# A change to a kernel

A Trainium2 kernel in raw Bass. Each change is traced through the code before it is run; then its result is given, and at the end why.

## The inputs

From the reference program:

~~~python
kernel_name = 'mk_gnn_resnorm_d4_gnn_r32_0c81b4'
~~~

The reference program's inputs, by name, type and shape:

~~~text
x: float32 [3125, 64]
src: int32 [103125]
dst: int32 [103125]
edge_attr_16: float32 [103125, 16]
edge_attr_64: float32 [103125, 64]
L0_gnn_W_node: float32 [64, 64]
L0_gnn_W_edge: float32 [16, 4]
L0_gnn_attn_src: float32 [4, 16]
L0_gnn_attn_dst: float32 [4, 16]
L0_gnn_ln_gamma: float32 [64]
L0_gnn_ln_beta: float32 [64]
L2_gnn_msg_W: float32 [3, 128, 64]
L2_gnn_msg_b: float32 [3, 64]
L2_gnn_agg_W: float32 [3, 128, 64]
L2_gnn_agg_b: float32 [3, 64]
L2_gnn_edge_W: float32 [2, 192, 64]
L2_gnn_edge_b: float32 [2, 64]
~~~

## The kernel

This version passes the check below. Parts that the changes do not touch are left out, as marked.

~~~python
import concourse.bass as bass
from concourse import mybir
from contextlib import ExitStack
F32, BF16, F16, I32 = mybir.dt.float32, mybir.dt.bfloat16, mybir.dt.float16, mybir.dt.int32
ALU = mybir.AluOpType
ACT = mybir.ActivationFunctionType
AX = mybir.AxisListType
P = 128
J = 4
CH = P * J
W = 24
JW = J * W
LAG = 2
D = 64
# ... lines 15 to 19 left out
        self.NB = -(-(n + W - 1) // P)
# ... lines 21 to 28 left out
def later(t, ring):
    return not (isinstance(t, int) and t < ring)
def pipeline(eng, n, stages, ring=4, windows=None):
    def turn(i, q0):
        if windows and q0 == 0:
            windows.load(i)
        for lag, step in stages:
# ... lines 36 to 38 left out
            if isinstance(i, int):
# ... lines 40 to 52 left out
class WindowBases:
    def __init__(self, nc, eng_type, S, G, ring):
        self.nc, self.eng_type, self.S, self.G, self.ring = nc, eng_type, S, G, ring
        self.place = 0
    def load(self, i):
        first, count = self.ring * (i - 1), 2 * self.ring
        if isinstance(i, int):
# ... lines 60 to 79 left out
        self.eng, self.sem, self.n = eng, sem, 0
# ... lines 81 to 84 left out
def phase_semaphores(nc, ctx, tag=""):
    taken = []
    def sem(name):
        taken.append(nc.alloc_semaphore(name=name + tag))
        return taken[-1]
    def close():
        nc.clear_and_free_semaphores(taken)
# ... lines 92 to 96 left out
def setup_phase(nc, S, G, x, src, dst, copies):
    TB = -(-S.T // P)
    with ExitStack() as ctx:
        sb = lambda name, shape, dt: ctx.enter_context(nc.sbuf_tensor(name, shape, dt))
        sem = phase_semaphores(nc, ctx)
# ... lines 102 to 114 left out
        ident_z, ident_ok, iotas, turned, moved, vch, cols_ok, topped, base_ok, spread = (
            sem(n) for n in ("ident_z", "ident_ok", "iotas", "turned", "moved", "vch", "cols_ok", "topped", "base_ok", "spread"))
        last = S.TF - (TB - 1) * P
        with nc.Block() as block:
# ... lines 119 to 136 left out
            def _(pool):
                pool.memset(G.ident[:, :], 0.0).then_inc(ident_z, 1)
# ... lines 139 to 144 left out
                pool.affine_select(out=G.ident[:, :], in_=G.ident[:, :], compare_op=ALU.not_equal, fill=1.0, base=0,
# ... lines 146 to 158 left out
            def _(dve):
# ... lines 160 to 176 left out
                link(dve.tensor_tensor(inside[:, :, :], inside[:, :, :], below[:, :, :], ALU.mult))
                link(dve.tensor_scalar(below[:, :, :], rows_f[:, 1, :, :], 0.0, None, ALU.is_ge))
                link(dve.tensor_tensor(inside[:, :, :], inside[:, :, :], below[:, :, :], ALU.mult))
# ... lines 180 to 191 left out
                link(dve.tensor_tensor(flags[:, 1:2], flags[:, 1:2], flags[:, 2:3], ALU.mult))
                link(dve.tensor_tensor(flags[:, 1:2], flags[:, 1:2], flags[:, 0:1], ALU.mult))
                link(dve.tensor_scalar(flags[:, 3:4], flags[:, 0:1], -float(S.NW - 1), float(S.NW), ALU.mult, ALU.add))
                link(dve.tensor_scalar(flags[:, 4:5], flags[:, 1:2], -1.0, 2.0, ALU.mult, ALU.add))
                link(dve.tensor_copy(G.control[:, 0:2], flags[:, 3:5]))
                link(dve.tensor_scalar(base_row[:, :], base_row[:, :], flags[:, 0:1], None, ALU.mult))
# ... lines 198 to 200 left out
                for k, out in enumerate((src_f, dst_f)):
                    for b in range(TB):
                        rows = min(P, S.T - b * P)
                        for j in range(J):
                            dve.wait_ge(turned, n + 1)
# ... lines 206 to 214 left out
                link(dve.tensor_tensor(G.rel[:, :, :], dst_f[:, :, :], ps_base[:, 0:S.T].unsqueeze(2).broadcast_to([P, S.T, J]), ALU.subtract))
                link(dve.tensor_scalar(blk_i[:, :, :], G.src_i[:, :].rearrange("p (t j) -> p t j", j=J), 7, None, ALU.arith_shift_right))
                link(dve.tensor_copy(G.src_b[:, :, :], blk_i[:, :, :]))
                link(dve.tensor_scalar(tmp[:, :, :], G.src_b[:, :, :], -float(P), None, ALU.mult))
                link(dve.tensor_tensor(G.src_r[:, :, :], src_f[:, :, :], tmp[:, :, :], ALU.add))
                link(dve.tensor_scalar(G.src_neg[:, :, :], G.src_r[:, :, :], -1.0, None, ALU.mult))
                dve.wait_ge(ident_ok, 1)
                link(dve.tensor_copy(G.ident_bf[:, :], G.ident[:, :]))
# ... lines 223 to 227 left out
                act.wait_ge(w_in, 16 * len(copies))
            @block.tensor
            def _(pe):
                pe.wait_ge(ident_ok, 1)
                pe.wait_ge(cols_ok, 1)
                pe.wait_ge(vch, 2)
                for b in range(TB):
                    pe.matmul(ps_top[0:1, b * P:(b + 1) * P], top_col[:, b:b + 1], G.ident[:, :], start=True, stop=True)
                pe.matmul(ps_count[0:1, 0:1], count_col[:, :], ones_col[:, :], start=True, stop=True).then_inc(topped, 1)
                pe.wait_ge(base_ok, 1)
                pe.matmul(ps_base[:, 0:S.T], ones_row[:, :], base_row[:, :], start=True, stop=True).then_inc(spread, 1)
                pe.wait_ge(rows_ready, 1)
                n = 0
                for k in range(2):
                    for b in range(TB):
                        rows = min(P, S.T - b * P)
                        for j in range(J):
                            if n >= 2:
                                pe.wait_ge(moved, n - 1)
                            pe.transpose(ps[n % 2][:, 0:rows],
                                         rows_f[0:rows, k, b, :].rearrange("t (p j) -> t p j", j=J)[:, :, j],
                                         G.ident[0:rows, 0:rows]).then_inc(turned, 1)
                            n += 1
def first_window_phase(nc, S, G, tag, tiles):
    with ExitStack() as ctx:
        done = phase_semaphores(nc, ctx, tag)("first_window")
        with nc.Block() as block:
            @block.vector
            def _(dve):
                dve.tensor_copy(G.window[:, :], G.iota_w[:, :]).then_inc(done, 1)
                dve.tensor_copy(G.base_cur[:, :], G.base_i[:, :]).then_inc(done, 1)
                for a in tiles:
                    dve.memset(a, 0.0).then_inc(done, 1)
                dve.wait_ge(done, 2 + len(tiles))
def next_window(dve, G, done):
    dve.tensor_scalar(G.window[:, :], G.window[:, :], float(W), None, ALU.add).then_inc(done, 1)
    dve.tensor_scalar(G.base_cur[:, :], G.base_cur[:, :], float(W), None, ALU.add).then_inc(done, 1)
    dve.wait_ge(done, 2)
def project_phase(nc, S, G, tag, wcat, wcols, outs):
    with ExitStack() as ctx:
        sb = lambda name, shape, dt: ctx.enter_context(nc.sbuf_tensor(name, shape, dt))
        sem = phase_semaphores(nc, ctx)
        staged = [sb(f"staged{tag}{u}", [P, D], F32) for u in (0, 1)]
        xT = [sb(f"xT{tag}{u}", [D + 1, P], F32) for u in (0, 1)]
        table = sb(f"tab{tag}", [P, S.NB, wcols], F32)
        ps_t = [ctx.enter_context(nc.psum_tensor(f"ps_t{tag}{u}", [P, 512], F32)) for u in (0, 1)]
        ps_m = [ctx.enter_context(nc.psum_tensor(f"ps_m{tag}{u}", [P, 512], F32)) for u in (0, 1)]
        st, tr, ev, mm, tb, out_done, ones, begun = (sem(n + tag) for n in ("st", "tr", "ev", "mm", "tb", "tab_out", "ones", "begun"))
        with nc.Block() as block:
            @block.sync
            def _(sp):
                sp.wait_ge(tb, S.NB)
                for c0, c1, dram in outs:
                    sp.dma_start(node_view(dram, S), table[:, :, c0:c1]).then_inc(out_done, 16)
                sp.wait_ge(out_done, 16 * len(outs))
            @block.gpsimd
            def _(pool):
                def stage(b, u, i):
                    if not (isinstance(i, int) and i == 0):
                        pool.wait_ge(tr, b - 1)
                    pool.tensor_copy(staged[u][:, :], G.x[:, bass.ds(b, 1), :].rearrange("p o c -> p (o c)")).then_inc(st, 1)
                blocks(pool, S.NB, stage)
# ... lines 290 to 305 stand in the diff
                    act.wait_ge(tr, b + 1)
                    if not (isinstance(i, int) and i == 0):
                        act.wait_ge(mm, b - 1)
                    act.copy(xT[u][0:D, :], ps_t[u][0:D, 0:P]).then_inc(ev, 1)
                blocks(act, S.NB, evacuate)
            @block.vector
            def _(dve):
                for u in (0, 1):
                    dve.memset(xT[u][D:D + 1, :], 1.0).then_inc(ones, 1)
                def keep(b, u, i):
                    dve.wait_ge(mm, b + 1)
                    dve.tensor_copy(table[:, bass.ds(b, 1), :].rearrange("p o c -> p (o c)"), ps_m[u][:, 0:wcols]).then_inc(tb, 1)
                blocks(dve, S.NB, keep)
def attention_weights_phase(nc, S, G):
    with ExitStack() as ctx:
        sem = phase_semaphores(nc, ctx)
        wT = ctx.enter_context(nc.sbuf_tensor("wT", [D, D], F32))
        ps = ctx.enter_context(nc.psum_tensor("ps_aw", [P, 512], F32))
        aw_turned, aw_copied, aw_product, aw_done = sem("aw_turned"), sem("aw_copied"), sem("aw_product"), sem("aw_done")
        with nc.Block() as block:
            @block.tensor
            def _(pe):
                pe.transpose(ps[0:D, 0:D], G.w0[0:D, 0:D], G.ident[0:D, 0:D]).then_inc(aw_turned, 1)
                pe.wait_ge(aw_copied, 1)
                pe.matmul(ps[0:D, D:D + 2 * H], wT[:, :], G.w_attn[0:D, :], start=True, stop=True).then_inc(aw_product, 1)
            @block.vector
            def _(dve):
                dve.wait_ge(aw_turned, 1)
                dve.tensor_copy(wT[:, :], ps[0:D, 0:D]).then_inc(aw_copied, 1)
                dve.wait_ge(aw_product, 1)
                dve.tensor_copy(G.w0[0:D, D:D + 2 * H], ps[0:D, D:D + 2 * H]).then_inc(aw_done, 1)
                dve.wait_ge(aw_done, 1)
def window_copy(table, base):
    rows = table[bass.ds(base, W), :]
    return bass.AP(rows.tensor, rows.offset, [[0, J]] + [list(a) for a in rows.ap])
def window_base(eng, S, G, t):
    return eng.value_load(G.base_cur[0:1, bass.ds(t, 1)], min_val=0, max_val=S.NP - W)
def one_hot(dve, S, G, out, t):
    return dve.tensor_tensor(out, G.rel[:, bass.ds(t, 1), :].rearrange("p o j -> p (o j)").unsqueeze(2).broadcast_to([P, J, W]),
                             G.window[:, :].unsqueeze(1).broadcast_to([P, J, W]), ALU.is_equal)
def load_edges(sp, S, tile, last_tile, edges, t, landed):
    if isinstance(t, int) and t == S.TF:
        full, rest, e0, c = S.TR // J, S.TR % J, S.TF * CH, edges.shape[1]
        sp.dma_start(last_tile[0:full, :], edges[e0:e0 + full * J, :].rearrange("(p j) c -> p (j c)", j=J)).then_inc(landed, 16)
        if rest:
            sp.dma_start(last_tile[full:full + 1, 0:rest * c],
                         edges[e0 + full * J:S.E, :].rearrange("(p j) c -> p (j c)", p=1)).then_inc(landed, 16)
    else:
        sp.dma_start(tile[:, :], edges[bass.ds(t * CH, CH), :].rearrange("(p j) c -> p (j c)", j=J)).then_inc(landed, 16)
def edges_landed(S, t, i):
    return 16 * (i + 1) + (16 if isinstance(t, int) and t == S.TF and S.TR % J else 0)
def attention_phase(nc, S, G, table0, tableA, edge_attr_16):
    C0 = D + H
    R = 10
    HALF = S.NB * W // 2
    with ExitStack() as ctx:
        sb = lambda name, shape, dt: ctx.enter_context(nc.sbuf_tensor(name, shape, dt))
        pb = lambda name, cols=512: ctx.enter_context(nc.psum_tensor(name, [P, cols], F32))
        sem = phase_semaphores(nc, ctx)
        ring = lambda f: [f(q) for q in range(R)]
        pair = lambda f: [f(q) for q in range(2)] * (R // 2)
        ea = ring(lambda q: sb(f"s_ea{q}", [P, J * 16], F32))
# ... lines 368 to 387 left out
        ps_t, ps_s, ps_m, ps_x, ps_e, ps_w = (pb("ps_" + n) for n in ("turned", "scores", "masked", "maxima", "spread", "sums"))
        ps_a = pb("ps_counts", 1024)
        ea_in, win_in, rows_in = (ring(lambda q: sem(f"s_{n}{q}")) for n in ("ea", "wi", "ri"))
        index_ok, indexing, gathering, oh_ok, key_ok, src_ok, winbd_ok, turned, evac, scored, score_ok, attn_ok, masked_ok = (
            sem("s_" + n) for n in ("index", "indexing", "gathering", "oh", "key", "src", "wbd", "turned", "evac", "scored", "score", "attn", "masked"))
# ... lines 393 to 396 left out
        with nc.Block() as block:
            @block.sync
            def _(sp):
                def load(t, q, i):
                    if later(t, R):
                        sp.wait_ge(turned, 2 * (t - R + 1))
                        sp.wait_ge(winbd_ok, t - R + 1)
                    elif isinstance(t, int) and t == 0:
# ... lines 405 to 422 left out
            def _(dve):
# ... lines 424 to 427 left out
                link(dve.tensor_tensor(valid[:, :, :], valid[:, :, :], tmp[:, :, :], ALU.mult))
                link(dve.tensor_scalar(key[:, :, :], key[:, :, :], float(S.NB), 1.0, ALU.mult, ALU.add))
                link(dve.tensor_tensor(key[:, :, :], G.src_b[:, :, :], key[:, :, :], ALU.add))
                link(dve.tensor_tensor(key[:, :, :], key[:, :, :], valid[:, :, :], ALU.mult))
                link(dve.tensor_scalar(key[:, :, :], key[:, :, :], -1.0, None, ALU.add))
                def build(t, q, i):
                    one_hot(dve, S, G, oh[q][:, :, :], t).then_inc(oh_ok, 1)
                    dve.wait_ge(win_in[q], 16 * (i + 1))
                    dve.tensor_tensor(winbd[q][:, :, :], win[q][:, :].unsqueeze(1).broadcast_to([JW, J, H]),
                                      G.blockmask[0:JW, :, :].broadcast_to([JW, J, H]), ALU.mult).then_inc(winbd_ok, 1)
# ... lines 438 to 440 left out
                def attend(t, q, i):
                    dve.wait_ge(rows_in[q], 16 * J * (i + 1))
                    dve.wait_ge(scored, t + 1)
                    dve.tensor_tensor(score[q][:, :, :], ps_s[:, 0:J * H].rearrange("p (j h) -> p j h", h=H),
                                      rows[q][:, :, D:C0], ALU.add).then_inc(score_ok, 1)
                    dve.wait_ge(score_ok, t + 1)
                    dve.scalar_tensor_tensor(rows[q][:, :, D:C0], score[q][:, :, :], 0.2, score[q][:, :, :], ALU.mult, ALU.max).then_inc(attn_ok, 1)
                    dve.wait_ge(attn_ok, t + 1)
                    dve.tensor_tensor(masked[q][:, :, :, :], rows[q][:, :, D:C0].unsqueeze(3).broadcast_to([P, J, H, W]),
                                      oh[q][:, :, :].unsqueeze(2).broadcast_to([P, J, H, W]), ALU.mult).then_inc(masked_ok, 1)
                def add_counts(t, q, i):
# ... lines 452 to 456 left out
                    dve.tensor_tensor(window, window, counts, ALU.add).then_inc(adj_ok, 1)
                def reduce(t, q, i):
                    dve.wait_ge(mask_turned, t + 1)
                    dve.reduce_max(mcol[q][:, :], ps_m[0:H * W, :], axis=AX.X).then_inc(mcol_ok, 1)
                    dve.wait_ge(mcol_ok, t + 1)
                    dve.tensor_scalar(mdiag[q][:, :], G.stack_id[0:H * W, :], mcol[q][:, 0:1], None, ALU.mult).then_inc(mdiag_ok, 1)
                def merge(t, q, i):
                    window = G.maxima[:, bass.ds(windows.base(), W)]
                    if isinstance(t, int) and t == 1:
# ... lines 466 to 468 left out
                def take_maxima(t, q, i):
                    window = G.maxima[:, bass.ds(windows.base(), W)]
                    dve.wait_ge(merged, min(t + LAG, S.T) if isinstance(t, int) else t + LAG)
                    dve.sem_inc(taking, 1)
                    dve.tensor_copy(mrep[q][:, :, :], window.unsqueeze(1).broadcast_to([H, J, W])).then_inc(mrep_ok, 1)
                def mask_maxima(t, q, i):
                    dve.wait_ge(mspread, t + 1)
                    dve.tensor_tensor(mbd[q][:, :, :], ps_x[0:JW, W:W + H].unsqueeze(1).broadcast_to([JW, J, H]),
                                      G.blockmask[0:JW, :, :].broadcast_to([JW, J, H]), ALU.mult).then_inc(mbd_ok, 1)
# ... lines 478 to 481 left out
                def weigh(t, q, i):
                    dve.wait_ge(exp_ok, t + 1)
                    dve.tensor_tensor(msg[q][:, :, 0:D].rearrange("p j (h d) -> p j h d", h=H),
                                      rows[q][:, :, 0:D].rearrange("p j (h d) -> p j h d", h=H),
                                      msg[q][:, :, D:C0].unsqueeze(3).broadcast_to([P, J, H, HD]), ALU.mult).then_inc(msg_ok, 1)
                def add(t, q, i):
                    window = G.acc[0:C0, bass.ds(windows.base(), W)]
                    dve.wait_ge(added, t) if later(t, 1) else None
                    dve.wait_ge(summed, t + 1)
                    dve.tensor_tensor(window, window, ps_w[0:C0, 0:W], ALU.add).then_inc(added, 1)
                windows = WindowBases(nc, mybir.EngineType.DVE, S, G, R)
                pipeline(dve, S.T, [(2, add_counts), (7, exponent), (6, mask_maxima), (2, attend), (4, merge), (5, take_maxima),
                                    (3, reduce), (7, weigh), (0, build), (8, add)], R, windows)
                next_window(dve, G, moved_on)
            @block.scalar
            def _(act):
# ... lines 498 to 502 left out
                def source_rows(t, q, i):
# ... lines 504 to 506 left out
                    for j in range(J):
                        ins = act.activation(away[q][:, j, :], G.iota_p[:, :], ACT.Abs, bias=G.src_neg[:, bass.ds(t, 1), j])
# ... lines 509 to 512 left out
                    act.activation(ohsrc[q][:, :, :], away[q][:, :, :], ACT.Relu, bias=1.0, scale=-1.0).then_inc(src_ok, 1)
                def evacuate(t, q, i):
                    if later(t, R):
                        act.wait_ge(spread, t - R + 1)
                    act.wait_ge(turned, 2 * (t + 1))
                    act.copy(ohT[q][:, :], ps_t[0:JW, 0:P]).then_inc(evac, 1)
                    if later(t, 2):
                        act.wait_ge(scored, t - 1)
                    act.copy(eaT[q][:, :], ps_t[0:J * 16, P:2 * P]).then_inc(evac, 1)
# ... lines 522 to 530 left out
            def _(pe):
                def spread_window(t, q, i):
# ... lines 533 to 535 left out
                    pe.matmul(ps_x[0:JW, W:W + H], mrep[q][:, :, :].rearrange("h j w -> h (j w)"), G.ident[0:H, 0:H],
                              start=True, stop=True).then_inc(mspread, 1)
                def turn(t, q, i):
# ... lines 539 to 542 left out
                    pe.transpose(ps_t[0:JW, 0:P], oh[q][:, :, :].rearrange("p j w -> p (j w)"), G.ident[:, :]).then_inc(turned, 1)
                    last = isinstance(t, int) and t == S.TF
                    pe.transpose(ps_t[0:J * 16, P:2 * P], (ea_last if last else ea[q])[:, :], G.ident[:, :]).then_inc(turned, 1)
# ... lines 546 to 563 left out
                def turn_masked(t, q, i):
# ... lines 565 to 567 left out
                    for j in range(J):
                        ins = pe.transpose(ps_m[0:H * W, j * P:(j + 1) * P], masked[q][:, j, :, :].rearrange("p h w -> p (h w)"), G.ident[:, :])
# ... lines 570 to 592 left out
def attention_nodes_phase(nc, S, G, table0):
# ... lines 594 to 596 left out
    with ExitStack() as ctx:
        sb = lambda name, shape, dt: ctx.enter_context(nc.sbuf_tensor(name, shape, dt))
        sem = phase_semaphores(nc, ctx)
# ... lines 600 to 602 left out
        h_in, turned, chain = sem("n_h_in"), sem("n_turned"), sem("n_chain")
        with nc.Block() as block:
# ... lines 605 to 609 left out
            def _(pe):
                for b in range(S.NB):
                    g, k = divmod(b, PER)
                    pe.transpose(ps[g][:, k * C0:(k + 1) * C0], G.acc[0:C0, b * P:(b + 1) * P], G.ident[0:C0, 0:C0]).then_inc(turned, 1)
            @block.vector
            def _(dve):
                link = Chain(dve, chain)
                for g in range(NG):
                    b0, b1 = g * PER, min((g + 1) * PER, S.NB)
                    dve.wait_ge(turned, b1)
                    link(dve.tensor_copy(sums[:, b0:b1, :], ps[g][:, 0:(b1 - b0) * C0].rearrange("p (b c) -> p b c", c=C0)))
                link(dve.tensor_scalar(sums[:, :, D:C0], sums[:, :, D:C0], 1e-8, None, ALU.add))
                link(dve.reciprocal(sums[:, :, D:C0], sums[:, :, D:C0]))
                for k in range(H):
                    link(dve.tensor_tensor(G.y[:, :, k * HD:(k + 1) * HD], sums[:, :, k * HD:(k + 1) * HD],
                                           sums[:, :, D + k:D + k + 1].broadcast_to([P, S.NB, HD]), ALU.mult))
                dve.wait_ge(h_in, 16)
                link(dve.tensor_tensor(G.y[:, :, :], G.y[:, :, :], h[:, :, :], ALU.add))
def norm_phase(nc, S, G, tag, affine, out):
    with ExitStack() as ctx:
        sb = lambda name, shape, dt: ctx.enter_context(nc.sbuf_tensor(name + tag, shape, dt))
        sem = phase_semaphores(nc, ctx, tag)
        centred, square = sb("centred", [P, S.NB, D], F32), sb("square", [P, S.NB, D], F32)
        mean, var, std, inv = (sb(n, [P, S.NB], F32) for n in ("mean", "var", "std", "inv"))
        chain, var_ok, std_ok = sem("nchain"), sem("var_ok"), sem("std_ok")
        wide = lambda a: a[:, :].unsqueeze(2).broadcast_to([P, S.NB, D])
        with nc.Block() as block:
            @block.vector
            def _(dve):
                link = Chain(dve, chain)
                link(dve.reduce_sum(mean[:, :], G.y[:, :, :], axis=AX.X))
                link(dve.tensor_scalar(mean[:, :], mean[:, :], 1.0 / D, None, ALU.mult))
                link(dve.tensor_tensor(centred[:, :, :], G.y[:, :, :], wide(mean), ALU.subtract))
                link(dve.tensor_tensor(square[:, :, :], centred[:, :, :], centred[:, :, :], ALU.mult))
                link(dve.reduce_sum(var[:, :], square[:, :, :], axis=AX.X))
                link(dve.tensor_scalar(var[:, :], var[:, :], 1.0 / D, 1e-5, ALU.mult, ALU.add))
# ... lines 646 to 648 left out
                if affine:
                    link(dve.tensor_tensor(centred[:, :, :], centred[:, :, :], wide(inv), ALU.mult))
                    row = lambda a: a.unsqueeze(1).broadcast_to([P, S.NB, D])
                    link(dve.tensor_tensor(centred[:, :, :], centred[:, :, :], row(G.gamma), ALU.mult))
                    link(dve.tensor_tensor(centred[:, :, :], centred[:, :, :], row(G.beta), ALU.add))
                    link(dve.tensor_tensor(out[:, :, :], centred[:, :, :], G.x[:, :, :], ALU.add))
                else:
                    link(dve.tensor_tensor(out[:, :, :], centred[:, :, :], wide(inv), ALU.mult))
# ... lines 657 to 662 left out
def count_product_phase(nc, S, G, tag, adj, parts, agg, wide_adj):
    A = (S.NB + 1) // 2
    with ExitStack() as ctx:
        sem = phase_semaphores(nc, ctx, tag)
        ps = [ctx.enter_context(nc.psum_tensor(f"ps_p{tag}{u}", [P, 512], F32)) for u in (0, 1)]
        product, taken, by_act, by_dve = (sem(n) for n in ("product", "taken", "by_act", "by_dve"))
        with nc.Block() as block:
            @block.tensor
            def _(pe):
                def multiply(m, u, i):
                    if later(m, 2):
                        pe.wait_ge(taken, m - 1)
                    pe.wait_ge(by_dve, m + 1)
                    pe.wait_ge(by_act, m + 1)
                    for b in range(S.NB):
                        ins = pe.matmul(ps[u][:, 0:1] if parts is None else ps[u][:, 0:3 * D], wide_adj[u][:, b, :],
                                        G.ones_bf[:, 0:1] if parts is None else parts[:, b, :], start=(b == 0), stop=(b == S.NB - 1))
                    ins.then_inc(product, 1)
                blocks(pe, S.NB, multiply)
            @block.scalar
            def _(act):
                def widen(m, u, i):
                    if later(m, 2):
                        act.wait_ge(product, m - 1)
# ... lines 687 to 689 left out
            def _(dve):
                def take(m, u):
                    dve.wait_ge(product, m + 1)
                    if parts is None:
                        dve.tensor_copy(agg[:, bass.ds(m, 1), 0], ps[u][:, 0:1]).then_inc(taken, 1)
                    else:
                        dve.reduce_sum(agg[:, bass.ds(m, 1), :].rearrange("p o c -> p (o c)"),
                                       ps[u][:, 0:3 * D].rearrange("p (s c) -> p c s", c=D), axis=AX.X).then_inc(taken, 1)
                def step(m, u, i):
                    if later(m, 2):
                        dve.wait_ge(product, m - 1)
# ... lines 701 to 705 left out
                dve.wait_ge(taken, S.NB)
def count_check_phase(nc, S, G, agg):
    with ExitStack() as ctx:
        sem = phase_semaphores(nc, ctx)
        total, ones = (ctx.enter_context(nc.sbuf_tensor(n, [P, 1], F32)) for n in ("c_total", "c_ones"))
        ps = ctx.enter_context(nc.psum_tensor("ps_check", [P, 512], F32))
        chain, summed = sem("c_chain"), sem("c_summed")
        with nc.Block() as block:
            @block.vector
            def _(dve):
                link = Chain(dve, chain)
# ... lines 717 to 721 left out
            def _(pe):
                pe.wait_ge(chain, 2)
                pe.matmul(ps[0:1, 0:1], total[:, :], ones[:, :], start=True, stop=True).then_inc(summed, 1)
def sparse_sum(nc, S, G, tag, agg, src_features, gather_index, scatter_index, table, room):
# ... lines 726 to 730 left out
    with ExitStack() as ctx:
        sem = phase_semaphores(nc, ctx, tag)
        chain, stored = sem("z_chain"), sem("z_stored")
        with nc.Block() as block:
            @block.vector
            def _(dve):
                link = Chain(dve, chain)
# ... lines 738 to 742 left out
                link(dve.tensor_tensor(rel[:, :], rel[:, :], G.real[:, :], ALU.mult))
                link(dve.tensor_tensor(rel[:, :], rel[:, :], G.real[:, :], ALU.add))
                link(dve.tensor_scalar(rel[:, :], rel[:, :], -1.0, None, ALU.add))
                link(dve.tensor_copy(window[:, :], G.iota_w[:, :]))
            @block.sync
            def _(sp):
                sp.wait_ge(chain, 6)
                sp.dma_start(node_view(table, S), feats[:, :, :]).then_inc(stored, 16)
                sp.wait_ge(stored, 16)
    with nc.Fori(0, S.NW) as p, ExitStack() as ctx:
        sem = phase_semaphores(nc, ctx, tag)
# ... lines 754 to 757 left out
        with nc.Block() as block:
# ... lines 759 to 778 left out
            def _(dve):
                def build(t, q, i):
                    if later(t, 4):
                        dve.wait_ge(summed, t - 3)
                    dve.tensor_tensor(oh[q][:, :, :], rel[:, bass.ds(t * J, J)].unsqueeze(2).broadcast_to([P, J, W]),
                                      window[:, :].unsqueeze(1).broadcast_to([P, J, W]), ALU.is_equal).then_inc(oh_ok, 1)
                pipeline(dve, S.T, [(0, build)])
                dve.wait_ge(summed, S.T)
                dve.tensor_copy(G.acc[0:D, bass.ds(p * W, W)], ps[0:D, 0:W]).then_inc(moved, 1)
                dve.tensor_scalar(window[:, :], window[:, :], float(W), None, ALU.add).then_inc(moved, 1)
                dve.wait_ge(moved, 2)
            @block.tensor
            def _(pe):
                def scatter(t, q, i):
                    pe.wait_ge(oh_ok, t + 1)
                    pe.wait_ge(rows_in[q], 16 * J * (i + 1))
                    for j in range(J):
                        first, last = isinstance(t, int) and t == 0 and j == 0, isinstance(t, int) and t == S.T - 1 and j == J - 1
# ... lines 797 to 799 left out
    with ExitStack() as ctx:
        sem = phase_semaphores(nc, ctx, tag)
        ps = [ctx.enter_context(nc.psum_tensor(f"ps_zt{tag}{u}", [P, 512], F32)) for u in (0, 1)]
        turned, taken = sem("z_turned"), sem("z_taken")
        with nc.Block() as block:
            @block.tensor
            def _(pe):
                for b in range(S.NB):
                    if b >= 2:
                        pe.wait_ge(taken, b - 1)
                    pe.transpose(ps[b % 2][:, 0:D], G.acc[0:D, b * P:(b + 1) * P], G.ident[0:D, 0:D]).then_inc(turned, 1)
            @block.vector
            def _(dve):
                for b in range(S.NB):
                    dve.wait_ge(turned, b + 1)
                    dve.tensor_copy(agg[:, b, :], ps[b % 2][:, 0:D]).then_inc(taken, 1)
                dve.wait_ge(taken, S.NB)
def propagate_nodes_phase(nc, S, G, tag, k, theta, agg, feat, source, parts, deg, dinv):
    wide = lambda a: a[:, :].unsqueeze(2).broadcast_to([P, S.NB, D])
    with ExitStack() as ctx:
        sem = phase_semaphores(nc, ctx, tag)
        chain, deg_ok, sqrt_ok = sem("pchain"), sem("deg_ok"), sem("sqrt_ok")
        with nc.Block() as block:
# ... lines 823 to 828 left out
            def _(dve):
                link = Chain(dve, chain)
                if k == 0:
# ... lines 832 to 836 left out
                    if theta:
                        link(dve.reciprocal(G.inv_cnt[:, :], deg[:, :]))
                        link(dve.tensor_scalar(G.y[:, :, :], G.x[:, :, :], 1.0 + theta[0], None, ALU.mult))
                    else:
                        link(dve.tensor_scalar(deg[:, :], agg[:, :, 0], 0.0, None, ALU.is_gt))
                        link(dve.tensor_tensor(dinv[:, :], dinv[:, :], deg[:, :], ALU.mult))
                        link(dve.tensor_copy(G.y[:, :, :], G.x[:, :, :]))
                else:
                    link(dve.tensor_tensor(agg[:, :, :], agg[:, :, :], wide(dinv), ALU.mult))
                    if theta:
                        link(dve.tensor_tensor(feat[:, :, :], feat[:, :, :], agg[:, :, :], ALU.subtract))
                        link(dve.scalar_tensor_tensor(G.y[:, :, :], feat[:, :, :], theta[k], G.y[:, :, :], ALU.mult, ALU.add))
                    else:
                        link(dve.tensor_tensor(feat[:, :, :], agg[:, :, :], wide(dinv), ALU.mult))
                        link(dve.tensor_tensor(G.y[:, :, :], G.y[:, :, :], feat[:, :, :], ALU.add))
                if k < 3:
                    if theta:
                        link(dve.tensor_tensor(source[:, :, :], feat[:, :, :], wide(dinv), ALU.mult))
# ... lines 855 to 859 left out
                elif not theta:
                    link(dve.scalar_tensor_tensor(G.y[:, :, :], G.y[:, :, :], 0.25, G.x[:, :, :], ALU.mult, ALU.add))
# ... lines 862 to 879 left out
def transpose_counts_phase(nc, S, G, adj, adjT):
# ... lines 881 to 883 left out
    with ExitStack() as ctx:
        sem = phase_semaphores(nc, ctx)
# ... lines 886 to 888 left out
        wide_act, wide_dve, turned, by_act, by_dve = (sem("tc_" + n) for n in ("wide_act", "wide_dve", "turned", "by_act", "by_dve"))
        n_act, n_dve = len(range(0, NG, 2)), len(range(1, NG, 2))
        def widen(eng, copy, widened, m, u, b0, b1):
            if later(m, 2):
                eng.wait_ge(turned, (m - 1) * NG)
            widen_block(eng, copy, S, adj, wide_adj[u], m, b0, b1).then_inc(widened, 1)
        def evacuate(eng, copy, done, widened, first, b0, b1):
            def take(m):
                for g in range(first, NG, 2):
                    c0, c1 = g * PER, min((g + 1) * PER, S.NB)
                    eng.wait_ge(turned, m * NG + g + 1)
# ... lines 900 to 906 left out
        with nc.Block() as block:
            @block.tensor
            def _(pe):
                def step(m, u, i):
                    pe.wait_ge(wide_act, m + 1)
                    pe.wait_ge(wide_dve, m + 1)
                    for g in range(NG):
# ... lines 914 to 921 left out
                        ins.then_inc(turned, 1)
# ... lines 923 to 929 left out
def edge_phase(nc, S, G, tag, table, target_table, w_edge, w_msg, edges, known=None, keep=None):
    L = len(w_edge)
    cols = (L + 1) * D
    with ExitStack() as ctx:
        sb = lambda name, shape, dt: ctx.enter_context(nc.sbuf_tensor(name + tag, shape, dt))
        pb = lambda name: ctx.enter_context(nc.psum_tensor(name + tag, [P, 512], F32))
        sem = phase_semaphores(nc, ctx, tag)
# ... lines 937 to 953 left out
        ps_t = pb("ps_t")
        ps_u, ps_n = per_level(lambda k: pb(f"ps_u{k}")), per_level(lambda k: pb(f"ps_n{k}"))
        ps_m, ps_w = pb("ps_m"), pb("ps_w")
        ea_in, win_in, rows_in = (ring(lambda q: sem(f"e_{n}{q}_")) for n in ("ea", "wi", "ri"))
        index_ok, indexing, gathering, oh_ok, winbd_ok, turned, cleared, moved_on = (
            sem("e_" + n + "_") for n in ("idx", "ing", "gat", "oh", "wbd", "turned", "clr", "moved_on"))
        updated, new_pre, new_ok, new_turned = (per_level(lambda k: sem(f"e_{n}{k}_")) for n in ("upd", "npre", "new", "nturn"))
        featT_ok = per_level(lambda k: sem(f"e_featT{k}_"), L + 1)
        ohT_ok, msg_mm, msg_pre, msg_ok, summed, added = (sem("e_" + n + "_") for n in ("ohT", "mm", "mpre", "msg", "sum", "add"))
# ... lines 963 to 967 left out
        with nc.Block() as block:
            @block.sync
            def _(sp):
                def load(t, q, i):
                    if later(t, R):
                        sp.wait_ge(turned if known is None else updated[0], t - R + 1)
                        if L:
                            sp.wait_ge(winbd_ok, t - R + 1)
                    elif known is None and isinstance(t, int) and t == 0:
# ... lines 977 to 1004 left out
            def _(dve):
                def build(t, q, i):
# ... lines 1007 to 1009 left out
                    if L:
# ... lines 1011 to 1013 left out
                        for k in range(L):
                            ins = dve.tensor_tensor(winbd[k][q][:, :, :], win[q][:, k * D:(k + 1) * D].unsqueeze(1).broadcast_to([JW, J, D]),
                                                    G.blockmask[0:JW, :, :].broadcast_to([JW, J, D]), ALU.mult)
                        ins.then_inc(winbd_ok, 1)
                def add_sources(k):
                    def step(t, q, i):
# ... lines 1020 to 1023 left out
                        dve.tensor_tensor(new[k][q][:, :, :], ps_u[k][:, 0:C].rearrange("p (j c) -> p j c", j=J),
                                          rows[q][:, :, k * D:(k + 1) * D], ALU.add).then_inc(new_pre[k], 1)
                    return step
                def add_message(t, q, i):
# ... lines 1028 to 1031 left out
                    dve.tensor_tensor(msg[q][:, :, :], ps_m[:, 0:C].rearrange("p (j c) -> p j c", j=J),
                                      rows[q][:, :, cols - D:cols], ALU.add).then_inc(msg_pre, 1)
                def add(t, q, i):
                    window = G.acc[0:D, bass.ds(windows.base(), W)]
# ... lines 1036 to 1038 left out
                    dve.tensor_tensor(window, window, ps_w[0:D, 0:W], ALU.add).then_inc(added, 1)
                windows = WindowBases(nc, mybir.EngineType.DVE, S, G, R)
                pipeline(dve, S.T, halves([(sources_at[k], add_sources(k)) for k in range(L)] +
                                          [(message_at, add_message), (1, build), (add_at, add)]), R, windows)
# ... lines 1043 to 1045 left out
            def _(act):
# ... lines 1047 to 1051 left out
                def evacuate(t, q, i):
                    act.wait_ge(turned, t + 1)
                    if later(t, R):
                        act.wait_ge(updated[L - 1] if L else msg_mm, t - R + 1)
                    if L:
                        act.copy(ohT[q][:, :], ps_t[0:JW, C:C + P]).then_inc(ohT_ok, 1)
                    if known is None:
                        act.copy(featT[0][q][:, :], ps_t[:, 0:C]).then_inc(featT_ok[0], 1)
# ... lines 1060 to 1082 left out
            def _(pe):
                def turn(t, q, i):
                    if known is not None:
# ... lines 1086 to 1088 left out
                        pe.transpose(ps_t[0:JW, C:C + P], oh[q][:, :, :].rearrange("p j w -> p (j w)"), G.ident[:, :]).then_inc(turned, 1)
                        return
                    pe.wait_ge(ea_in[q], edges_landed(S, t, i))
                    if later(t, 1):
                        pe.wait_ge(featT_ok[0], t)
                    if L:
                        pe.wait_ge(oh_ok, t + 1)
                        pe.transpose(ps_t[0:JW, C:C + P], oh[q][:, :, :].rearrange("p j w -> p (j w)"), G.ident[:, :])
                    a = ea_last if isinstance(t, int) and t == S.TF else ea[q]
                    pe.transpose(ps_t[:, 0:P], half(a, 0), G.ident[:, :])
                    pe.transpose(ps_t[:, P:2 * P], half(a, 1), G.ident[:, :]).then_inc(turned, 1)
                def update(k):
                    def step(t, q, i):
                        pe.wait_ge(winbd_ok, t + 1)
                        pe.wait_ge(ohT_ok, t + 1)
                        if later(t, 1):
                            pe.wait_ge(new_pre[k], t)
                        if k == 0 and known is not None:
                            pe.wait_ge(ea_in[q], 16 * (i + 1))
                        else:
                            pe.wait_ge(featT_ok[k], t + 1)
                        spread = winbd[k][q][:, :, :].rearrange("p j c -> p (j c)")
                        for n in (0, 1):
                            pe.matmul(half(ps_u[k], n), ohT[q][:, :], spread[:, n * P:(n + 1) * P], start=True, stop=False)
                            ins = pe.matmul(half(ps_u[k], n), half(featT[k][q], n), w_edge[k], start=False, stop=True)
                        ins.then_inc(updated[k], 1)
                    return step
                def turn_new(k):
                    def step(t, q, i):
                        if later(t, 1):
                            pe.wait_ge(featT_ok[k + 1], t)
                        pe.wait_ge(new_ok[k], t + 1)
                        a = new[k][q][:, :, :].rearrange("p j c -> p (j c)")
                        pe.transpose(half(ps_n[k], 0), a[:, 0:P], G.ident[:, :])
                        pe.transpose(half(ps_n[k], 1), a[:, P:2 * P], G.ident[:, :]).then_inc(new_turned[k], 1)
                    return step
                def messages(t, q, i):
                    if later(t, 1):
                        pe.wait_ge(msg_pre, t)
                    pe.wait_ge(featT_ok[L], t + 1)
                    pe.matmul(half(ps_m, 0), half(featT[L][q], 0), w_msg, start=True, stop=True)
                    pe.matmul(half(ps_m, 1), half(featT[L][q], 1), w_msg, start=True, stop=True).then_inc(msg_mm, 1)
                def scatter(t, q, i):
                    if L == 0:
                        pe.wait_ge(oh_ok, t + 1)
                    if later(t, 1):
                        pe.wait_ge(added, t)
                    pe.wait_ge(msg_ok, t + 1)
                    for j in range(J):
                        ins = pe.matmul(ps_w[0:D, 0:W], msg[q][:, j, :], oh[q][:, j, :], start=(j == 0), stop=(j == J - 1))
                    ins.then_inc(summed, 1)
                stages = [(turn_at, turn)]
                for k in range(L):
                    stages += [(update_at[k], update(k)), (turn_new_at[k], turn_new(k))]
                pipeline(pe, S.T, halves(stages + [(messages_at, messages), (scatter_at, scatter)]), R)
def node_update_phase(nc, S, G, tag, w_sum, w_self, bias, out):
    with ExitStack() as ctx:
        sb = lambda name, shape, dt: ctx.enter_context(nc.sbuf_tensor(name + tag, shape, dt))
        sem = phase_semaphores(nc, ctx, tag)
        xT = [sb(f"u_xT{u}", [D, P], F32) for u in (0, 1)]
        hid, square = sb("u_hid", [P, S.NB, D], F32), sb("u_square", [P, S.NB, D], F32)
# ... lines 1150 to 1169 stand in the diff
                    act.wait_ge(turned, b + 1)
                    if b >= 2:
                        act.wait_ge(product, b - 1)
                    act.copy(xT[b % 2][:, :], ps_t[b % 2][0:D, 0:P]).then_inc(copied, 1)
                act.wait_ge(sq_ok, 1)
                act.activation(norm[:, :], norm[:, :], ACT.Sqrt).then_inc(root_ok, 1)
            @block.vector
# ... lines 1177 to 1185 stand in the diff
                link(dve.tensor_scalar(hid[:, :, :], hid[:, :, :], 0.0, None, ALU.max))
                link(dve.tensor_tensor(square[:, :, :], hid[:, :, :], hid[:, :, :], ALU.mult))
                link(dve.reduce_sum(norm[:, :], square[:, :, :], axis=AX.X))
                link(dve.tensor_scalar(norm[:, :], norm[:, :], 1e-24, None, ALU.max))
                dve.sem_inc(sq_ok, 1)
                dve.wait_ge(root_ok, 1)
                link(dve.reciprocal(norm[:, :], norm[:, :]))
                link(dve.tensor_tensor(G.x[:, :, :], hid[:, :, :], norm[:, :].unsqueeze(2).broadcast_to([P, S.NB, D]), ALU.mult))
                if out:
                    link(dve.tensor_tensor(G.y[:, :, :], G.x[:, :, :], G.x0[:, :, :], ALU.add))
def store_phase(nc, S, G, out):
    with ExitStack() as ctx:
        out_done = ctx.enter_context(nc.semaphore("out_done"))
        with nc.Block() as block:
            @block.sync
            def _(sp):
                sp.dma_start(out[0:S.NF * P, :].rearrange("(b p) c -> p b c", p=P), G.x[:, 0:S.NF, :]).then_inc(out_done, 16)
                sp.dma_start(out[S.NF * P:S.N, :], G.x[0:S.NR, S.NF, :]).then_inc(out_done, 16)
                sp.wait_ge(out_done, 32)
class Space:
    pass
def gnn_program(nc, x, src, dst, edge_attr_16, edge_attr_64, W_node, W_edge, attn_src, attn_dst, ln_gamma, ln_beta,
                msg_W, msg_b, agg_W, agg_b, edge_W, edge_b, out):
    S = Shapes(x.shape[0], src.shape[0])
    G = Space()
    C0 = D + H
    dram = lambda name, cols: nc.dram_tensor(name, (S.NP, cols), F32, kind="Internal").ap()
    table0, tableA = dram("table0", C0), dram("table_target", H)
    src_table = [dram(f"src_table{l}", (l + 1) * D) for l in range(3)]
    dst_table = [None] + [dram(f"dst_table{l}", l * D) for l in (1, 2)]
    table_c, target_table_c = dram("table_c", 2 * D), dram("target_table_c", D)
    sparse_table = dram("sparse_table", D)
    features = nc.dram_tensor("features", (S.T * P, J * D), F32, kind="Internal").ap()
    with ExitStack() as ctx:
        sb = lambda name, shape, dt: ctx.enter_context(nc.sbuf_tensor(name, shape, dt))
        G.ident, G.ident_bf = sb("ident", [P, P], F32), sb("ident_bf", [P, P], BF16)
        G.blockmask = sb("blockmask", [P, J, 1], F32)
        G.stack_id = sb("stack_id", [P, W], F32)
        G.iota_w, G.iota_p = sb("iota_w", [P, W], F32), sb("iota_p", [P, P], F16)
        G.ones_bf = sb("ones_bf", [P, 1], BF16)
        G.x, G.y = (sb(n, [P, S.NB, D], F32) for n in ("x", "y"))
        G.src_i, G.dst_i = sb("src_i", [P, S.T * J], I32), sb("dst_i", [P, S.T * J], I32)
        G.real = sb("real", [P, S.T * J], mybir.dt.uint8)
        G.control = sb("control", [1, 4], I32)
        G.inv_cnt = sb("inv_cnt", [P, S.NB], F32)
        G.acc = sb("acc", [C0, S.NP], F32)
        widths = {"w0": D + 2 * H, "w_attn": 2 * H, "w_edge16": J * H, "gamma": D, "beta": D,
                  "table_w0": D, "table_w1": 3 * D, "table_w2": 3 * D, "msg0": P, "msg1": P, "msg2": P, "edge0": P, "edge1": P,
                  "sum0": D, "sum1": D, "sum2": D, "self0": D, "self1": D, "self2": D, "bias0": D, "bias1": D, "bias2": D}
        G.weights = sb("weights", [P, sum(widths.values())], F32)
        at, wt = 0, {}
        for name, width in widths.items():
            wt[name] = G.weights[:, at:at + width]
            at += width
        G.w0, G.w_attn, G.w_edge16, G.gamma, G.beta = (wt[n] for n in ("w0", "w_attn", "w_edge16", "gamma", "beta"))
        flat = lambda a: a.rearrange("(o c) -> o c", o=1)
        everywhere = lambda a: flat(a).broadcast_to([P, D])
        copies = [(G.w0[0:D, 0:D], W_node), (G.gamma, everywhere(ln_gamma)), (G.beta, everywhere(ln_beta))]
        for k, a in enumerate((attn_src, attn_dst)):
            for h in range(H):
                copies.append((G.w_attn[h * HD:(h + 1) * HD, k * H + h:k * H + h + 1], a[h, :].rearrange("(c o) -> c o", o=1)))
        for j in range(J):
            copies.append((G.w_edge16[j * 16:(j + 1) * 16, j * H:(j + 1) * H], W_edge))
        for l in range(3):
# ... lines 1250 to 1253 left out
            copies += [(wt[f"sum{l}"][0:D, :], agg_W[l, 0:D, :]), (wt[f"self{l}"][0:D, :], agg_W[l, D:2 * D, :]),
                       (wt[f"bias{l}"], everywhere(agg_b[l, :]))]
# ... lines 1256 to 1260 left out
        G.adj = sb("adj", [P, S.NB, S.NP], mybir.dt.uint8)
        with ExitStack() as edge_ctx:
# ... lines 1263 to 1265 left out
            with ExitStack() as first:
# ... lines 1267 to 1275 left out
                with nc.Fori(0, sweeps):
                    first_window_phase(nc, S, G, "S", [G.acc[:, :], G.adj[:, :, :]])
# ... lines 1278 to 1282 left out
            with ExitStack() as own:
                propagate(nc, S, G, "1", G.adj, (1.0, 0.8, 0.5, 0.3), G.src_i, G.dst_i, sparse_table,
                          lambda n, s, d: own.enter_context(nc.sbuf_tensor(n, s, d)))
            norm_phase(nc, S, G, "1", False, G.x)
            with nc.sbuf_tensor("x0", [P, S.NB, D], F32) as G.x0:
                keep_x_phase(nc, S, G)
                for l in range(3):
# ... lines 1290 to 1298 left out
                    first_window_phase(nc, S, G, "ABC"[l], [G.acc[:, :]])
# ... lines 1300 to 1316 left out
                    node_update_phase(nc, S, G, "ABC"[l], wt[f"sum{l}"][0:D, :], wt[f"self{l}"][0:D, :], wt[f"bias{l}"], l == 2)
# ... lines 1318 to 1324 left out
    def __init__(self, tile, at=0):
        self.tile, self.at = tile, at
# ... lines 1327 to 1342 left out
def kernel(**inputs):
# ... lines 1344 to 1349 left out
    for name in _INS:
        a = _np.ascontiguousarray(inputs[name])
        arrays[f"in_{name}_dram"] = a
        args.append(nc.dram_tensor(f"in_{name}_dram", a.shape, _mybir.dt.from_np(a.dtype), kind="ExternalInput").ap())
    args.append(nc.dram_tensor("out_0_dram", inputs["x"].shape, _mybir.dt.float32, kind="ExternalOutput").ap())
# ... lines 1355 to 1357 left out
~~~

## The check

Each version is built for the chip and then run in the instruction-level simulator with its race detector on. The run must end, and the outputs must be finite and agree with the reference within bounds. A version can fail by a data race, a semaphore race, a deadlock, NaN or inf, wrong values, a read of memory that it has not written, or a refusal by the build. The simulator fills memory that was never written with NaN and refuses most reads of bytes that still belong to an earlier tile.

## Change 1, to the kernel above

~~~diff
--- before.py
+++ after.py
@@ -290,16 +290,21 @@
             @block.tensor
             def _(pe):
                 pe.wait_ge(ones, 2)
+                def multiply(b, u):
+                    if later(b, 2):
+                        pe.wait_ge(tb, b - 1)
+                    pe.wait_ge(ev, b + 1)
+                    pe.matmul(ps_m[u][:, 0:wcols], xT[u][:, :], wcat, start=True, stop=True).then_inc(mm, 1)
                 def project(b, u, i):
                     pe.wait_ge(st, b + 1)
-                    if not (isinstance(i, int) and i == 0):
+                    if later(b, 2):
                         pe.wait_ge(ev, b - 1)
-                        pe.wait_ge(tb, b - 1)
                     pe.sem_inc(begun, 1)
                     pe.transpose(ps_t[u][0:D, 0:P], staged[u][:, :], G.ident[:, :]).then_inc(tr, 1)
-                    pe.wait_ge(ev, b + 1)
-                    pe.matmul(ps_m[u][:, 0:wcols], xT[u][:, :], wcat, start=True, stop=True).then_inc(mm, 1)
+                    if later(b, 1):
+                        multiply(b - 1, 1 - u)
                 blocks(pe, S.NB, project)
+                multiply(S.NB - 1, (S.NB - 1) % 2)
             @block.scalar
             def _(act):
                 def evacuate(b, u, i):
@@ -1150,20 +1155,24 @@
         norm = sb("u_norm", [P, S.NB], F32)
         ps_t = [ctx.enter_context(nc.psum_tensor(f"ps_ut{tag}{u}", [P, 512], F32)) for u in (0, 1)]
         ps_m = [ctx.enter_context(nc.psum_tensor(f"ps_um{tag}{u}", [P, 512], F32)) for u in (0, 1)]
-        turned, copied, product, scaled, taken, chain, sq_ok, root_ok = (
-            sem("u_" + n) for n in ("turned", "copied", "product", "scaled", "taken", "chain", "sq", "root"))
+        turned, copied, product, taken, chain, sq_ok, root_ok = (
+            sem("u_" + n) for n in ("turned", "copied", "product", "taken", "chain", "sq", "root"))
         with nc.Block() as block:
             @block.tensor
             def _(pe):
+                def multiply(b):
+                    if b >= 2:
+                        pe.wait_ge(taken, b - 1)
+                    pe.matmul(ps_m[b % 2][:, 0:D], G.acc[0:D, b * P:(b + 1) * P], w_sum, start=True, stop=True)
+                    pe.wait_ge(copied, b + 1)
+                    pe.matmul(ps_m[b % 2][:, D:2 * D], xT[b % 2][:, :], w_self, start=True, stop=True).then_inc(product, 1)
                 for b in range(S.NB):
-                    u = b % 2
                     if b >= 2:
                         pe.wait_ge(copied, b - 1)
-                        pe.wait_ge(taken, b - 1)
-                    pe.transpose(ps_t[u][0:D, 0:P], G.x[:, b, :], G.ident[:, :]).then_inc(turned, 1)
-                    pe.matmul(ps_m[u][:, 0:D], G.acc[0:D, b * P:(b + 1) * P], w_sum, start=True, stop=True)
-                    pe.wait_ge(copied, b + 1)
-                    pe.matmul(ps_m[u][:, D:2 * D], xT[u][:, :], w_self, start=True, stop=True).then_inc(product, 1)
+                    pe.transpose(ps_t[b % 2][0:D, 0:P], G.x[:, b, :], G.ident[:, :]).then_inc(turned, 1)
+                    if b >= 1:
+                        multiply(b - 1)
+                multiply(S.NB - 1)
             @block.scalar
             def _(act):
                 for b in range(S.NB):
@@ -1177,9 +1186,8 @@
             def _(dve):
                 for b in range(S.NB):
                     dve.wait_ge(product, b + 1)
-                    dve.tensor_scalar(hid[:, b, :], ps_m[b % 2][:, 0:D], G.inv_cnt[:, b:b + 1], None, ALU.mult).then_inc(scaled, 1)
-                    dve.wait_ge(scaled, b + 1)
-                    dve.tensor_tensor(hid[:, b, :], hid[:, b, :], ps_m[b % 2][:, D:2 * D], ALU.add).then_inc(taken, 1)
+                    dve.scalar_tensor_tensor(hid[:, b, :], ps_m[b % 2][:, 0:D], G.inv_cnt[:, b:b + 1], ps_m[b % 2][:, D:2 * D],
+                                             ALU.mult, ALU.add).then_inc(taken, 1)
                 dve.wait_ge(taken, S.NB)
                 link = Chain(dve, chain)
                 link(dve.tensor_tensor(hid[:, :, :], hid[:, :, :], bias.unsqueeze(1).broadcast_to([P, S.NB, D]), ALU.add))
~~~

### Trace

1. The diff, hunk by hunk.
 - `project_phase`, PE queue: the matmul moves into `multiply(b, u)`, issued for block b-1 after the transpose of block b, with a last call after `blocks`. It touches `ps_t`, `ps_m`, `xT`, and `ev`, `tb`, `mm`, `tr`, `st`.
 - `node_update_phase`, semaphores: `scaled` is dropped.
 - `node_update_phase`, PE queue: the same one-block skew, with `copied`, `taken`, `product`, `turned`.
 - `node_update_phase`, DVE: `tensor_scalar` plus `tensor_tensor` become one `scalar_tensor_tensor`, reading `ps_m[b % 2]` columns 0:64 and 64:128, scalar `G.inv_cnt[:, b:b + 1]`, output `hid[:, b, :]`.

2. Projection, first trips. PE order is T0, T1, M0, T2, M1, T3, M2. T0 waits `st` 1 and T1 waits `st` 2. The pool stages blocks 0 and 1 freely and block 2 after `tr` 1, so `staged[0]` is not overwritten before T0 has read it. M0 waits `ev` 1, and ACT raises that after its wait for `tr` 1. T2 waits `ev` 1, which protects `ps_t[0]`. No cycle appears.

3. Can ACT overwrite `xT[0]` before M0 has read it? `act.wait_ge(mm, b - 1)` at b=2 needs `mm` 1. PE issues M0 before T2, and evacuation 2 also needs `tr` 3. M0 needs only `ev` 1, so ACT 2 waits for an instruction already in front. At a middle trip, b=5, M4 waits `ev` 5 and `tb` 3; T5 waited `ev` 4; ACT 5 waits `tr` 6 and `mm` 4, and M3 precedes T5. The order closes.

4. Is `ps_m[u]` free when M(b) starts? `if later(b, 2): pe.wait_ge(tb, b - 1)` gives M2 a wait for `tb` 1, when DVE has copied block 0 out of `ps_m[0]`. For a runtime b, `multiply(b - 1, 1 - u)` passes a runtime value, so `later` is true. At b=2 the inner wait is `tb` >= 0, harmless since M1 first uses `ps_m[1]`. The body of `blocks` is left out. The guard `isinstance(i, int) and i == 0` fits an integer first pair and u equal to b's parity.

5. The last trip. After `blocks`, `multiply(S.NB - 1, (S.NB - 1) % 2)` waits `tb` S.NB-2 and `ev` S.NB, then raises `mm` to S.NB. DVE's last `keep` waits for that count and SP waits `tb` S.NB. Every matmul is issued once: 0 to S.NB-2 inside the loop, S.NB-1 outside. `pe.wait_ge(ones, 2)` still precedes every matmul, so row D of `xT` is written. `begun` has no waiter in the printed lines and is still raised once per block.

6. Bank conflicts in the projection. Each `ps_t` and `ps_m` tensor is [P, 512] F32, 2 KiB per partition, one bank. While ACT reads `ps_t[0]`, T1 writes `ps_t[1]` and M0 writes `ps_m[0]`; T2 is held by `ev`. DVE reads `ps_m[0]` while M1 writes `ps_m[1]`. No shared bank is left unguarded.

7. Node update on PE. The order is T0, T1, M0, T2, M1. M(b) has two matmuls in `ps_m[b % 2]`, columns 0:64 and 64:128, each with start and stop. Does the second start disturb the first? The Trainium skill (PSUM) says the start flag clears only written bits over the bank, not data, and neither result accumulates further, so both stay. T2 waits `copied` 1. M2 waits `taken` 1. ACT at b=2 waits `product` 1, raised by M0, which lies before T2. The final call M(S.NB-1) waits `taken` S.NB-2 and `copied` S.NB, both reached without later PE work.

8. Does `product` cover the first, unmarked matmul of M(b)? The TensorE page of the Trainium skill says matmuls start and complete in program order, so the second's increment implies the first's write. DVE therefore sees both halves.

9. Removing `scaled`. Its waiter `dve.wait_ge(scaled, b + 1)` ordered the in-place read of `hid` after its write. The fused instruction no longer reads `hid`, so that hazard is gone. The next reader of `hid` follows `dve.wait_ge(taken, S.NB)`, and `taken` rises once per block as before.

10. The fused operands. The form is `scalar_tensor_tensor(out, in0, scalar, in1, ALU.mult, ALU.add)`: (in0 * scalar) + in1, arithmetically the same result. Places: out is SBUF, the scalar is SBUF [P, 1], in0 is `ps_m[b % 2][:, 0:D]`, and in1 is `ps_m[b % 2][:, D:2 * D]`. Both tensor inputs lie in PSUM, in the same bank. Is that legal on VectorE?

11. The PSUM page of the Trainium skill states that a VectorE instruction may take at most one tensor input from PSUM, and that trn2 reads a second as zeros without an error. Pointer scalars are exempt, but in1 is a full [128, 64] tensor input. The removed pair obeyed the limit: the `tensor_scalar` read one PSUM half, and the `tensor_tensor` paired SBUF `hid` with the other. The printed `attention_phase` adds likewise pair `ps_s` with SBUF `rows` and `ps_w` with SBUF `G.acc`. The new instruction breaks the limit in every block of all three layers.

12. What follows? A builder that enforces the operand rule refuses the instruction before any run. One that lets it through to a machine following the rule gives `hid` = sum times `inv_cnt` plus 0, losing the `w_self` term: finite and wrong. The printed code does not show which check exists.

13. Weighing. The two PE skews close: their riskiest accesses are the `ps_t` and `xT` reuse, held by `ev`, `mm`, `copied` and `product`. The double-PSUM `scalar_tensor_tensor` is certain on every schedule. Since the operand kinds are static, a refusal at build time is the expected first failure, with wrong values second.

Verdict before the run: the build refuses it (chance of passing: 12 in 100).

### Result

The version was refused by the build.

~~~text
AssertionError: scalar_tensor_tensor: in0 and in1 cannot both be in PSUM; an instruction reads at most one non-scalar input from PSUM (copy one to SBUF first)
  line 1363, in kernel: gnn_program(nc, *args)
  line 1325, in gnn_program: node_update_phase(nc, S, G, "ABC"[l], wt[f"sum{l}"][0:D, :], wt[f"self{l}"][0:D, :], wt[f"bias{l}"], l == 2)
  line 1185, in node_update_phase: @block.vector
  line 1189, in _: dve.scalar_tensor_tensor(hid[:, b, :], ps_m[b % 2][:, 0:D], G.inv_cnt[:, b:b + 1], ps_m[b % 2][:, D:2 * D],
~~~

## Trying a fix

Steps 10 and 11 found this fault. The message's in0 and in1 at line 1189 are `ps_m[b % 2][:, 0:D]` and `ps_m[b % 2][:, D:2 * D]`. One half has to meet an SBUF operand, so the pair through `hid` and its `scaled` wait return.

~~~diff
--- before.py
+++ after.py
@@ -1156,6 +1156,6 @@
         ps_t = [ctx.enter_context(nc.psum_tensor(f"ps_ut{tag}{u}", [P, 512], F32)) for u in (0, 1)]
         ps_m = [ctx.enter_context(nc.psum_tensor(f"ps_um{tag}{u}", [P, 512], F32)) for u in (0, 1)]
-        turned, copied, product, taken, chain, sq_ok, root_ok = (
-            sem("u_" + n) for n in ("turned", "copied", "product", "taken", "chain", "sq", "root"))
+        turned, copied, product, scaled, taken, chain, sq_ok, root_ok = (
+            sem("u_" + n) for n in ("turned", "copied", "product", "scaled", "taken", "chain", "sq", "root"))
         with nc.Block() as block:
             @block.tensor
@@ -1187,6 +1187,7 @@
                 for b in range(S.NB):
                     dve.wait_ge(product, b + 1)
-                    dve.scalar_tensor_tensor(hid[:, b, :], ps_m[b % 2][:, 0:D], G.inv_cnt[:, b:b + 1], ps_m[b % 2][:, D:2 * D],
-                                             ALU.mult, ALU.add).then_inc(taken, 1)
+                    dve.tensor_scalar(hid[:, b, :], ps_m[b % 2][:, 0:D], G.inv_cnt[:, b:b + 1], None, ALU.mult).then_inc(scaled, 1)
+                    dve.wait_ge(scaled, b + 1)
+                    dve.tensor_tensor(hid[:, b, :], hid[:, b, :], ps_m[b % 2][:, D:2 * D], ALU.add).then_inc(taken, 1)
                 dve.wait_ge(taken, S.NB)
                 link = Chain(dve, chain)
~~~

Each VectorE instruction now has one PSUM tensor input. `scaled` orders the in-place read of `hid`, and `taken` follows both reads of the bank, so PE may reuse it. The semaphore total is that of the passing kernel. The remaining risk is a fault hidden by the refusal in either PE skew, most likely at the runtime trips of `blocks`, whose body is left out; the counts in steps 2 to 7 close. Chance of passing: 92 in 100.

The patched version passed the check.

The run confirms that one PSUM tensor input per instruction satisfies the build, and that both PE skews pass together with the restored pair; neither skew was run alone, and the patched version was not run on a chip. The patch cures the fault. It gives up one part of the change, the fused instruction and the dropped `scaled`. The forecast's risk at the runtime trips rested on the left-out body of `blocks`.

## Why change 1 failed

The limit of one tensor input from PSUM for a VectorE instruction decides the case. It is stated by the build's message and by the PSUM page of the Trainium skill. Before the change, SBUF `hid` carried the scaled half between two instructions, so each of them read a single PSUM slice, and `scaled` ordered the second one's read of `hid` after the first one's write.

On a chip. The build refuses this version, so no program exists and nothing reaches a chip.

The trace in hindsight. The forecast was right, by the true cause. Step 10 asked where each operand lies, and step 11 decided the case. Step 6 has a false detail that does not touch the verdict: M0 does not write `ps_m[0]` while ACT reads `ps_t[0]`, because `pe.wait_ge(ev, b + 1)` holds M0 until ACT's copy of block 0 is done, and ACT's copy of block 2 waits for M0 through `mm`. Step 12 left open whether the builder checks the limit; step 13's expectation of a refusal was a guess there, and the message settles it. Step 4 rested on the left-out body of `blocks`. The patched version keeps the skewed PE order of steps 2 to 8 and passed in the simulator, which agrees with the conclusions of those steps.

To carry over. When a VectorE instruction is given two tensor inputs, by fusing or otherwise, list the memory of each: at most one may lie in PSUM, and a per-partition scalar operand does not count. For `scalar_tensor_tensor` the build refuses two PSUM slices as in0 and in1.
